# A change to a kernel

A Trainium2 kernel in Tile for eight cores. Each change is traced through the code before it is run; then its result is given, and at the end why.

## The inputs

From the reference program:

~~~python
kernel_name = 'mk_adj_preln_d4_adj_256_f066d0'
~~~

The reference program's inputs, by name, type and shape, before any split over the cores:

~~~text
x: bfloat16 [128, 64, 256]
adj: bfloat16 [64, 64]
L0_gnn_Wg0: bfloat16 [256, 256]
L0_gnn_bg0: bfloat16 [256]
L0_gnn_Wg1: bfloat16 [256, 256]
L0_gnn_bg1: bfloat16 [256]
L0_gnn_Wih: bfloat16 [4, 1024, 256]
L0_gnn_Whh: bfloat16 [4, 1024, 256]
L0_gnn_bih: bfloat16 [4, 1024]
L0_gnn_bhh: bfloat16 [4, 1024]
L1_gnn_W1: bfloat16 [512, 256]
L1_gnn_b1: bfloat16 [512]
L1_gnn_g1: bfloat16 [512]
L1_gnn_be1: bfloat16 [512]
L1_gnn_W2: bfloat16 [256, 512]
L1_gnn_b2: bfloat16 [256]
L1_gnn_g2: bfloat16 [256]
L1_gnn_be2: bfloat16 [256]
L2_gnn_W: bfloat16 [3, 256, 256]
L2_gnn_bias: bfloat16 [256]
L3_gnn_Wqkv: bfloat16 [256, 768]
L3_gnn_Wo: bfloat16 [256, 256]
~~~

## The kernel

This version passes the check below.

~~~python
from concourse import bass, mybir
from concourse.libnrt import logical_to_physical_core_id
from concourse.masks import make_identity
from concourse.replica_groups import CoreAddress, get_dma_mask_from_physical
AX = ("core_a", "core_b", "hbm")
F32 = mybir.dt.float32
BF = mybir.dt.bfloat16
ACT = mybir.ActivationFunctionType
ALU = mybir.AluOpType
GROUPS = [list(range(8))]
T = 64
NT = 8
EPS = 1e-5
BIG = 1e30
def input_shard_spec():
    return {
        "x": (AX, None, None),
        "L0_gnn_Wih": (None, AX, None),
        "L0_gnn_Whh": (None, AX, None),
    }
def kernel(tc, ins, outs):
    nc = tc.nc
    PE, DVE, SC, PO = nc.tensor, nc.vector, nc.scalar, nc.gpsimd
    out = outs[0]
    with (
        tc.sbuf_pool(name="const", bufs=1) as cp,
        tc.sbuf_pool(name="work", bufs=1) as wp,
        tc.sbuf_pool(name="rot", bufs=4) as rp,
        tc.psum_pool(name="ps", bufs=8) as pp,
    ):
        def bank(name="bank"):
            return pp.tile([128, 512], F32, name=name, tag="bank")
        def bankb(name="bankb"):
            return pp.tile([128, 1024], BF, name=name, tag="bank")
        ENG = mybir.EngineType
        startup = tc.manual_schedule(engines={ENG.PE, ENG.Activation, ENG.DVE, ENG.SP})
        startup.__enter__()
        SC.preload_act_table_set("sigmoid_and_others")
        xb = wp.tile([128, NT, 256], BF, name="xb")
        xsrc = ins["x"][:, :, :].rearrange("(n two) t d -> (two t) n d", two=2)
        wnat = wp.tile([128, 2, 4, 256], BF, name="wnat")
        nc.sync.dma_start(out=wnat[:, 0, 0:2], in_=ins["L0_gnn_Wih"][0:2].rearrange("p g k -> g p k"))
        nc.sync.dma_start(out=xb[:, 0:2], in_=xsrc[:, 0:2])
        nc.sync.dma_start(out=wnat[:, 1, 1:2], in_=ins["L0_gnn_Whh"][1:2].rearrange("p g k -> g p k"))
        warm = wp.tile([128, 512], BF, name="warm")
        DVE.memset(warm[:], 0.0)
        abd = cp.tile([128, 128], BF, name="abd")
        DVE.memset(abd[:], 0.0)
        nc.scalar.dma_start(out=abd[0:64, 0:64], in_=ins["adj"][:, :])
        nc.scalar.dma_start(out=abd[64:128, 64:128], in_=ins["adj"][:, :])
        bb = cp.tile([32, 2, 128], BF, name="bb")
        nc.scalar.dma_start(out=bb[:, 0], in_=ins["L0_gnn_bih"][:, :].rearrange("p (c f) -> (p c) f", f=128))
        nc.scalar.dma_start(out=bb[:, 1], in_=ins["L0_gnn_bhh"][:, :].rearrange("p (c f) -> (p c) f", f=128))
        def load(name, shape, src, eng=None):
            t = cp.tile(shape, BF, name=name)
            (eng or nc.sync).dma_start(out=t[:], in_=src)
            return t
        nc.sync.dma_start(out=xb[:, 2:4], in_=xsrc[:, 2:4])
        wg0 = load("wg0", [128, 2, 256], ins["L0_gnn_Wg0"][:, :].rearrange("(k p) o -> p k o", p=128))
        bg0 = load("bg0", [1, 256], ins["L0_gnn_bg0"][:].unsqueeze(0))
        nc.sync.dma_start(out=xb[:, 4:8], in_=xsrc[:, 4:8])
        wg1 = load("wg1", [128, 2, 256], ins["L0_gnn_Wg1"][:, :].rearrange("(k p) o -> p k o", p=128))
        bg1 = load("bg1", [1, 256], ins["L0_gnn_bg1"][:].unsqueeze(0))
        nc.sync.dma_start(out=wnat[:, 0, 2:4], in_=ins["L0_gnn_Wih"][2:4].rearrange("p g k -> g p k"))
        nc.sync.dma_start(out=wnat[:, 1, 2:4], in_=ins["L0_gnn_Whh"][2:4].rearrange("p g k -> g p k"))
        idf = cp.tile([128, 128], F32, name="idf")
        make_identity(nc, idf[:])
        idb = cp.tile([128, 128], BF, name="idb")
        DVE.tensor_copy(idb[:], idf[:])
        ones = cp.tile([128, 128], BF, name="ones")
        DVE.memset(ones[:], 1.0)
        epst = cp.tile([128, 1], F32, name="epst")
        DVE.memset(epst[:], EPS)
        def keep_warm(n, rhs=None):
            ps = bank()
            for _ in range(n):
                PE.matmul(ps[:], warm[:, 0:128], warm[:] if rhs is None else rhs, start=True, stop=True)
        keep_warm(10)
        wmine = [wp.tile([128, 768], BF, name="wm0"), wp.tile([128, 1024], BF, name="wm1")]
        wall = [wp.tile([128, 8, 768], BF, name="wall0", tag="big0", padded_shape=[128, 8, 1024]), wp.tile([128, 8, 1024], BF, name="wall1", tag="big1")]
        wcol = {}
        for ti, keys in ((0, ((0, 0), (1, 0), (1, 1))), (1, ((2, 0), (2, 1), (3, 0), (3, 1)))):
            for i, (p, m) in enumerate(keys):
                for kh in range(2):
                    wcol[p, m, kh] = (ti, (2 * i + kh) * 128)
        def share(ti):
            items = [(k, v[1]) for k, v in wcol.items() if v[0] == ti]
            ps = bankb()
            for (p, m, kh), c in items:
                PE.transpose(ps[:, c : c + 128], wnat[:, m, p, kh * 128 : (kh + 1) * 128], idb[:])
            n = 128 * len(items)
            (DVE.tensor_copy if ti else SC.copy)(wmine[ti][:], ps[:, 0:n])
            with tc.collective(replica_groups=GROUPS, shared_outs=[wall[ti][:]], sems=1) as cc:
                (recv,) = cc.sems
                cc.remote_dma_broadcast_einops(wall[ti][:], wmine[ti][:], remote_sem=recv, repeat="R p f -> S p R f")
                cc.wait_inc(recv, 16, acquire=[wall[ti][:]])
        share(0)
        keep_warm(2)
        adjT = cp.tile([128, 128], BF, name="adjT")
        pt = bankb()
        PE.transpose(pt[:, 0:128], abd[:], idb[:])
        rs = cp.tile([1, 2, 128], BF, name="rs")
        pr = bank()
        DVE.tensor_copy(adjT[:], pt[:, 0:128])
        def adj_prep():
            keep_warm(3)
            PE.matmul(pr[0:1, 0:128], ones[:, 0:1], adjT[:], start=True, stop=True)
            SC.copy(rs[0:1, 0], pr[0:1, 0:128])
            SC.copy(rs[0:1, 1], pr[0:1, 0:128])
            keep_warm(3)
        mhalf = cp.tile([128, 2], F32, name="mhalf")
        PO.memset(mhalf[:], -0.5)
        def ln_stats(xin, on_pool=False):
            st = rp.tile([128, 2, 6], F32, name="lnst")
            mv = rp.tile([128, 2, 2], F32, name="lnmv")
            for j in range(2):
                DVE.bn_stats(st[:, j], xin[:, j])
                DVE.bn_aggr(mv[:, j], st[:, j])
            rstd = rp.tile([128, 2], F32, name="lnr")
            if on_pool:
                PO.tensor_scalar_add(rstd[:], mv[:, :, 1], EPS)
                PO.tensor_tensor(rstd[:], rstd[:], mhalf[:], ALU.pow)
                return mv, rstd
            SC.activation(rstd[:], mv[:, :, 1], ACT.Ln, bias=epst[:])
            SC.activation(rstd[:], rstd[:], ACT.Exp, scale=-0.5)
            return mv, rstd
        def ln_center(xs, mv, dst):
            for j in range(2):
                DVE.tensor_scalar(dst[:, j], xs[:, j], mv[:, j, 0:1], 0.0, ALU.subtract, ALU.max)
        def scaled(mat, rstd, width, eng):
            outm = rp.tile([128, 2, width], BF, name="scm", tag=f"scm{width}")
            for j in range(2):
                eng.tensor_scalar_mul(outm[:, j], mat, rstd[:, j : j + 1])
            return outm
        def run(gens, skew):
            live, todo, r = [], list(gens), 0
            while todo or live:
                if todo and r % skew == 0:
                    live.append(todo.pop(0))
                for gen in list(live):
                    try:
                        next(gen)
                    except StopIteration:
                        live.remove(gen)
                r += 1
        X0 = wp.tile([128, 2, 1024], BF, name="X0")
        def agg(src, rhs):
            dst = rp.tile([128, 2, 256], BF, name="agd", tag="agd")
            for fh, evac in ((0, DVE.tensor_copy), (1, SC.copy)):
                ps = bank()
                for j in range(2):
                    PE.matmul(ps[:, j * 128 : (j + 1) * 128], src[:, j, fh * 128 : (fh + 1) * 128], rhs(j), start=True, stop=True)
                evac(dst[:, fh], ps[:, 0:256])
            return dst
        def gnn(u):
            xs = xb[:, 2 * u : 2 * u + 2]
            mv, rstd = ln_stats(xs, True)
            yield
            hn = rp.tile([128, 2, 256], BF, name="hn")
            ln_center(xs, mv, hn)
            if u == 0:
                adj_prep()
            yield
            ar = scaled(adjT[:], rstd, 128, DVE)
            a1 = agg(hn, lambda j: ar[:, j])
            if u == 0:
                keep_warm(3)
            yield
            ps = bank()
            for j in range(2):
                o = ps[:, j * 256 : (j + 1) * 256]
                for kh in range(2):
                    PE.matmul(o, a1[:, kh, j * 128 : (j + 1) * 128], wg0[:, kh], start=(j == 0 and kh == 0), stop=False, skip_group_check=True)
            PE.matmul(ps[:], rs[0:1, 0], bg0[0:1].unsqueeze(1).broadcast_to([1, 2, 256]), start=False, stop=True, skip_group_check=True)
            h1 = rp.tile([128, 2, 256], BF, name="h1")
            SC.activation(h1[:].rearrange("p a b -> p (a b)"), ps[:], ACT.Relu)
            yield
            a2 = agg(h1, lambda j: adjT[:])
            yield
            ps = bank()
            for oh in range(2):
                o = ps[:, oh * 256 : (oh + 1) * 256]
                for kh in range(2):
                    PE.matmul(o, wg1[:, kh, oh * 128 : (oh + 1) * 128], a2[:, kh], start=(kh == 0), stop=False)
                PE.matmul(o, bg1[0:1, oh * 128 : (oh + 1) * 128], rs[0:1, 0:2].rearrange("p a b -> p (a b)"), start=False, stop=True)
            SC.activation(X0[:, :, u * 256 : (u + 1) * 256], ps[:].rearrange("p (a b) -> p a b", a=2), ACT.Relu)
            yield
        run([gnn(u) for u in range(4)], 1)
        bias = cp.tile([128, 32], F32, name="bias")
        pb = bank()
        for i in range(2):
            PE.matmul(pb[:, 0:32], bb[:, i], idb[0:32, 0:32], start=(i == 0), stop=(i == 1))
        bias_ready = DVE.tensor_copy(bias[:], pb[:, 0:32])
        startup.__exit__(None, None, None)
        with tc.issue_after(bias_ready.ins):
            share(1)
        def late(name, shape, src):
            t = cp.tile(shape, BF, name=name)
            flat = t[:] if len(shape) == 2 else t[:].rearrange({3: "p a b -> p (a b)", 4: "p a b c -> p (a b c)"}[len(shape)])
            PO.tensor_copy(flat[0:1, 0:1], wall[1][0:1, 0, 0:1])
            nc.sync.dma_start(out=t[:], in_=src)
            return t
        w1n = late("w1n", [128, 4, 256], ins["L1_gnn_W1"][:, :].rearrange("(c p) d -> p c d", p=128))
        w2n = late("w2n", [128, 2, 512], ins["L1_gnn_W2"][:, :].rearrange("(c p) d -> p c d", p=128))
        wqkv = late("wqkv", [128, 2, 768], ins["L3_gnn_Wqkv"][:, :].rearrange("(c p) d -> p c d", p=128))
        won = late("won", [128, 2, 256], ins["L3_gnn_Wo"][:, :].rearrange("(c p) d -> p c d", p=128))
        wl2 = late("wl2", [128, 3, 2, 256], ins["L2_gnn_W"][:, :, :].rearrange("k (c p) d -> p k c d", p=128))
        b2r = cp.tile([1, 256], BF, name="b2r")
        nc.sync.dma_start(out=b2r[:], in_=ins["L2_gnn_bias"][:].unsqueeze(0))
        gbn = cp.tile([12, 128], BF, name="gbn")
        nc.sync.dma_start(out=gbn[0:4], in_=ins["L1_gnn_g1"][:].rearrange("(c f) -> c f", f=128))
        nc.sync.dma_start(out=gbn[4:8], in_=ins["L1_gnn_be1"][:].rearrange("(c f) -> c f", f=128))
        nc.sync.dma_start(out=gbn[8:10], in_=ins["L1_gnn_g2"][:].rearrange("(c f) -> c f", f=128))
        nc.sync.dma_start(out=gbn[10:12], in_=ins["L1_gnn_be2"][:].rearrange("(c f) -> c f", f=128))
        def wT(p, m, blk, kh):
            ti, c = wcol[p, m, kh]
            return wall[ti][:, blk, c : c + 128]
        H = wp.tile([128, 2, 16, T], BF, name="H")
        GI, GF, GG, GO = 0, 1, 2, 3
        last_tanh = [None]
        last_mm = [None]
        def lstm_step(p, s, b0, b1, xview, hprev, cst, hout):
            nw = T // p
            nb = b1 - b0
            N = nb * nw
            gates = [GI, GG, GF, GO] if s else [GI, GG, GO]
            act = {}
            for ga in gates:
                gt = rp.tile([128, 2, N], BF, name=f"g{ga}_{p}", tag=f"g{ga}", bufs=2, padded_shape=[128, 2, 512])
                act[ga] = gt
                per = 2 if 2 * N <= 512 else 1
                for h0_ in range(0, 2, per):
                    ps = bank()
                    first = True
                    todo = []
                    for m, rhs in ((0, xview), (1, hprev)):
                        if rhs is None:
                            continue
                        for hh in range(per):
                            for kh in range(2):
                                todo.append((m, hh, kh, rhs))
                    for i, (m, hh, kh, rhs) in enumerate(todo):
                        blk = ga * 2 + h0_ + hh
                        last_mm[0] = PE.matmul(
                            ps[:, hh * N : (hh + 1) * N], wT(p - 1, m, blk, kh), rhs(kh),
                            start=(i == 0), stop=(i == len(todo) - 1), skip_group_check=True,
                        )
                    for hh in range(per):
                        blk = ga * 2 + h0_ + hh
                        SC.activation(
                            gt[:, h0_ + hh], ps[:, hh * N : (hh + 1) * N],
                            ACT.Tanh if ga == GG else ACT.Sigmoid,
                            bias=bias[:, (p - 1) * 8 + blk : (p - 1) * 8 + blk + 1],
                        )
            c = rp.tile([128, 2, N], BF, name=f"c_{p}", tag="c", bufs=4, padded_shape=[128, 2, 512])
            if s:
                t1 = rp.tile([128, 2, N], BF, name=f"t1_{p}", tag="t1", bufs=2, padded_shape=[128, 2, 512])
                DVE.tensor_mul(t1[:], act[GI][:], act[GG][:])
                t2 = rp.tile([128, 2, N], BF, name=f"t2_{p}", tag="t2", bufs=2, padded_shape=[128, 2, 512])
                DVE.tensor_mul(t2[:], act[GF][:], cst[:])
                DVE.tensor_add(c[:], t1[:], t2[:])
            else:
                DVE.tensor_mul(c[:], act[GI][:], act[GG][:])
            th = rp.tile([128, 2, N], BF, name=f"th_{p}", tag="th", bufs=2, padded_shape=[128, 2, 512])
            last_tanh[0] = SC.activation(th[:], c[:], ACT.Tanh)
            hout(act[GO], th)
            return c
        def lstm(p, groups):
            nw = T // p
            state = [None] * len(groups)
            hp = [None] * len(groups)
            for s in range(p):
                for gi, (b0, b1) in enumerate(groups):
                    nb = b1 - b0
                    N = nb * nw
                    if p == 1:
                        def xview(kh, b0=b0, b1=b1):
                            return X0[:, kh, b0 * T : b1 * T]
                    else:
                        def xview(kh, b0=b0, b1=b1):
                            return H[:, kh, b0:b1, s : s + p * (nw - 1) + 1 : p]
                    hv = None
                    if s:
                        def hv(kh, t=hp[gi]):
                            return t[:, kh]
                    if s == p - 1:
                        def hout(o, th, b0=b0, b1=b1, nb=nb):
                            for kh in range(2):
                                dst = H[:, kh, b0:b1, p - 1 : p - 1 + p * (nw - 1) + 1 : p]
                                DVE.tensor_mul(
                                    dst, o[:, kh].rearrange("q (b w) -> q b w", b=nb),
                                    th[:, kh].rearrange("q (b w) -> q b w", b=nb),
                                )
                    else:
                        ht = rp.tile([128, 2, N], BF, name=f"h_{p}", tag="h", bufs=4, padded_shape=[128, 2, 256])
                        def hout(o, th, ht=ht):
                            DVE.tensor_mul(ht[:], o[:], th[:])
                    state[gi] = lstm_step(p, s, b0, b1, xview, hv, state[gi], hout)
                    if s < p - 1:
                        hp[gi] = ht
        two = [(0, 8), (8, 16)]
        lstm(1, two)
        lstm(2, two)
        with tc.issue_after(bias_ready.ins):
            An = cp.tile([128, 128], F32, name="An")
            DVE.tensor_add(An[:], abd[:], idf[:])
            AnT = cp.tile([128, 128], F32, name="AnT")
            DVE.tensor_add(AnT[:], adjT[:], idf[:])
            deg = cp.tile([128, 4], F32, name="deg")
            DVE.reduce_sum(deg[:, 0:1], An[:], axis=mybir.AxisListType.X)
            DVE.reduce_sum(deg[:, 1:2], AnT[:], axis=mybir.AxisListType.X)
            dg = cp.tile([128, 128], F32, name="dg")
            DVE.tensor_mul(dg[:], An[:], idf[:])
            DVE.reduce_sum(deg[:, 2:3], dg[:], axis=mybir.AxisListType.X)
            DVE.tensor_add(deg[:, 3:4], deg[:, 0:1], deg[:, 1:2])
            DVE.tensor_sub(deg[:, 3:4], deg[:, 3:4], deg[:, 2:3])
            dinv = cp.tile([128, 1], F32, name="dinv")
            PO.tensor_tensor(dinv[:], deg[:, 3:4], mhalf[:, 0:1], ALU.pow)
            DVE.tensor_scalar_mul(dg[:], idf[:], dinv[:])
            ps = bank()
            PE.matmul(ps[:, 0:128], An[:], dg[:], start=True, stop=True)
            AhT = cp.tile([128, 128], BF, name="AhT")
            DVE.tensor_scalar_mul(AhT[:], ps[:, 0:128], dinv[:])
            amask = cp.tile([128, 3, 128], BF, name="amask")
            DVE.tensor_mul(amask[:, 0], adjT[:], idb[:])
            PO.affine_select(out=amask[:, 1], in_=adjT[:], compare_op=ALU.is_gt, fill=0.0, base=0, pattern=[[-1, 128]], channel_multiplier=1)
            PO.affine_select(out=amask[:, 2], in_=adjT[:], compare_op=ALU.is_gt, fill=0.0, base=0, pattern=[[1, 128]], channel_multiplier=-1)
            nmask = cp.tile([128, 128], BF, name="nmask")
            DVE.tensor_scalar_mul(nmask[:], abd[:], -1.0)
            DVE.memset(nmask[64:128, 0:64], BIG)
            PO.affine_select(out=nmask[:], in_=nmask[:], compare_op=ALU.is_ge, fill=BIG, base=0, pattern=[[-1, 128]], channel_multiplier=1)
        w1T = cp.tile([128, 2, 512], BF, name="w1T")
        for dk in range(2):
            ps = bankb()
            for c in range(4):
                PE.transpose(ps[:, c * 128 : (c + 1) * 128], w1n[:, c, dk * 128 : (dk + 1) * 128], idb[:])
            DVE.tensor_copy(w1T[:, dk], ps[:, 0:512])
        w2T = cp.tile([128, 4, 256], BF, name="w2T")
        ps = bankb()
        for hk in range(4):
            for c in range(2):
                PE.transpose(ps[:, hk * 256 + c * 128 : hk * 256 + (c + 1) * 128], w2n[:, c, hk * 128 : (hk + 1) * 128], idb[:])
        DVE.tensor_copy(w2T[:].rearrange("p a b -> p (a b)"), ps[:])
        gb = cp.tile([128, 12], F32, name="gb")
        psb = bankb()
        PE.transpose(psb[:, 0:12], gbn[:], idb[0:12, 0:12])
        DVE.tensor_copy(gb[:], psb[:, 0:12])
        lstm(3, two)
        wqkT = cp.tile([128, 3, 2, 256], BF, name="wqkT")
        for m in range(3):
            ps = bankb()
            for ck in range(2):
                for ih in range(2):
                    PE.transpose(ps[:, ck * 256 + ih * 128 : ck * 256 + (ih + 1) * 128], wqkv[:, ih, m * 256 + ck * 128 : m * 256 + (ck + 1) * 128], idb[:])
            DVE.tensor_copy(wqkT[:, m].rearrange("p a b -> p (a b)"), ps[:, 0:512])
        Mneg = cp.tile([128, 2, 256], BF, name="Mneg")
        Wvo = cp.tile([128, 2, 256], BF, name="Wvo")
        ps = bank()
        for ih in range(2):
            for ck in range(2):
                PE.matmul(ps[:, ih * 256 : (ih + 1) * 256], wqkT[:, 0, ck, ih * 128 : (ih + 1) * 128], wqkT[:, 1, ck], start=(ck == 0), stop=(ck == 1))
        DVE.tensor_scalar_mul(Mneg[:].rearrange("p a b -> p (a b)"), ps[:], -1.0 / 16.0)
        ps = bank()
        for ih in range(2):
            for ck in range(2):
                PE.matmul(ps[:, ih * 256 : (ih + 1) * 256], wqkT[:, 2, ck, ih * 128 : (ih + 1) * 128], won[:, ck], start=(ck == 0), stop=(ck == 1))
        DVE.tensor_copy(Wvo[:].rearrange("p a b -> p (a b)"), ps[:])
        lstm(4, two)
        with tc.issue_after(last_tanh[0].ins):
            SC.preload_act_table_set("natural_log_exp_and_others")
        with tc.issue_after(last_mm[0].ins):
            keep_warm(8)
        Hf = H[:].rearrange("p k b t -> p k (b t)")
        x1b = wp.tile([128, NT, 256], BF, name="x1b")
        ag = wp.tile([128, 2, 1024], BF, name="ag")
        z1 = wp.tile([128, 4, 1024], BF, name="z1")
        st1 = wp.tile([128, 4, 2, 6], F32, name="st1")
        def flat(t):
            return t.rearrange("p a b -> p (a b)")
        def tok_residual(xs, feat, u):
            ps = bank()
            PE.matmul(ps[:], idb[:], flat(xs), start=True, stop=False, skip_group_check=True)
            n = 0
            for j in range(2):
                tt = 2 * u + j
                for kh in range(2):
                    n += 1
                    PE.matmul(ps[:, j * 256 + kh * 128 : j * 256 + (kh + 1) * 128], feat(kh, tt), idb[:], start=False, stop=(n == 4), skip_group_check=True)
            return ps
        def l1(u):
            ps = tok_residual(xb[:, 2 * u : 2 * u + 2], lambda kh, tt: Hf[:, kh, tt * 128 : (tt + 1) * 128], u)
            xs = x1b[:, 2 * u : 2 * u + 2]
            SC.activation(flat(xs), ps[:], ACT.Copy)
            mv, rstd = ln_stats(xs)
            keep_warm(3, flat(xs))
            yield
            hn = rp.tile([128, 2, 256], BF, name="hn")
            ln_center(xs, mv, hn)
            ar = scaled(AhT[:], rstd, 128, DVE)
            yield
            ps = bank()
            for fh in range(2):
                for j in range(2):
                    PE.matmul(ps[:, fh * 256 + j * 128 : fh * 256 + (j + 1) * 128], hn[:, j, fh * 128 : (fh + 1) * 128], ar[:, j], start=True, stop=True)
            SC.copy(ag[:, :, u * 256 : (u + 1) * 256], ps[:].rearrange("p (a b) -> p a b", a=2))
            yield
            if u % 2:
                g = u // 2
                for c in range(4):
                    ps = bank()
                    for dk in range(2):
                        last_mm[0] = PE.matmul(ps[:], w1T[:, dk, c * 128 : (c + 1) * 128], ag[:, dk, g * 512 : (g + 1) * 512], start=(dk == 0), stop=(dk == 1))
                    DVE.bn_stats(st1[:, c, g], ps[:])
                    SC.activation(z1[:, c, g * 512 : (g + 1) * 512], ps[:], ACT.Copy)
                    yield
        run([l1(u) for u in range(4)], 1)
        def bn_exchange(st, nblk, goff, name):
            mine = wp.tile([128, nblk, 3], F32, name=f"mine{name}")
            PO.memset(mine[:], 1.0)
            for c in range(nblk):
                DVE.bn_aggr(mine[:, c, 1:3], flat(st[:, c]))
            ev = wp.tile([128, 8, nblk * 3], F32, name=f"ev{name}")
            with tc.collective(replica_groups=GROUPS, shared_outs=[ev[:]], sems=1) as cc:
                (recv,) = cc.sems
                cc.remote_dma_broadcast_einops(ev[:], flat(mine[:]), remote_sem=recv, repeat="R p f -> S p R f")
                cc.wait_inc(recv, 16, acquire=[ev[:]])
            gm = wp.tile([128, nblk, 2], F32, name=f"gm{name}")
            for c in range(nblk):
                DVE.bn_aggr(gm[:, c], ev[:, :, c * 3 : c * 3 + 3])
            r = wp.tile([128, nblk], F32, name=f"rs{name}")
            SC.activation(r[:], gm[:, :, 1], ACT.Ln, bias=epst[:])
            SC.activation(r[:], r[:], ACT.Exp, scale=-0.5)
            s = wp.tile([128, nblk], F32, name=f"sc{name}")
            nsh = wp.tile([128, nblk], F32, name=f"ns{name}")
            sh = wp.tile([128, nblk], F32, name=f"sh{name}")
            DVE.tensor_mul(s[:], r[:], gb[:, goff : goff + nblk])
            DVE.tensor_mul(nsh[:], gm[:, :, 0], s[:])
            DVE.tensor_sub(sh[:], gb[:, goff + nblk : goff + 2 * nblk], nsh[:])
            DVE.tensor_sub(nsh[:], nsh[:], gb[:, goff + nblk : goff + 2 * nblk])
            return s, sh, nsh
        with tc.issue_after(last_mm[0].ins):
            keep_warm(16)
        s1, sh1, nsh1 = bn_exchange(st1, 4, 0, "a")
        z2ps = []
        st2 = wp.tile([128, 2, 2, 6], F32, name="st2")
        for g in range(2):
            gs = slice(g * 512, (g + 1) * 512)
            for c in range(4):
                if c == 3:
                    SC.activation(z1[:, c, gs], z1[:, c, gs], ACT.Relu, bias=sh1[:, c : c + 1], scale=s1[:, c : c + 1])
                else:
                    DVE.tensor_scalar(z1[:, c, gs], z1[:, c, gs], s1[:, c : c + 1], nsh1[:, c : c + 1], ALU.mult, ALU.max)
            for o in range(2):
                ps = bank()
                for c in range(4):
                    last_mm[0] = PE.matmul(ps[:], w2T[:, c, o * 128 : (o + 1) * 128], z1[:, c, gs], start=(c == 0), stop=(c == 3))
                DVE.bn_stats(st2[:, o, g], ps[:])
                z2ps.append((o, g, ps))
        with tc.issue_after(last_mm[0].ins):
            keep_warm(14)
        s2, sh2, _ = bn_exchange(st2, 2, 8, "b")
        z2 = wp.tile([128, 2, 1024], BF, name="z2")
        for o, g, ps in z2ps:
            dst = z2[:, o, g * 512 : (g + 1) * 512]
            if o:
                SC.activation(dst, ps[:], ACT.Identity, bias=sh2[:, o : o + 1], scale=s2[:, o : o + 1])
            else:
                DVE.tensor_scalar(dst, ps[:], s2[:, o : o + 1], sh2[:, o : o + 1], ALU.mult, ALU.add)
        gbig = [wp.tile([128, 2, 8, 512], BF, name=f"gath{i}", tag=f"big{i}") for i in range(2)]
        gath = [gbig[u // 2][:, u % 2] for u in range(4)]
        osrc = out[:, :, :].rearrange("(r n two) t d -> (two t) r n d", two=2, r=8)
        def send(u, mine):
            for arm in tc.SwitchCoreId([ENG.Pool, ENG.SP], n=256):
                rank = arm.logical % 8
                first = arm.logical - rank
                cores = [logical_to_physical_core_id(first + r, arm.node_id_4) for r in range(8)]
                root = CoreAddress.from_physical(cores[0])
                masks = [get_dma_mask_from_physical(c, cores[0]) for c in cores]
                cc.remote_dma(gath[u][:, rank], mine, remote_sem=cc.sems[u], pid=root.pnc, routing_id=root.rid, dma_engine_mask=masks[rank])
                if rank == 0:
                    cc.wait_inc(cc.sems[u], sum(m.bit_count() for m in masks), acquire=[gath[u]])
                    for n in range(2):
                        nc.sync.dma_start(out=osrc[:, :, 2 * u + n], in_=gath[u][:, :, n * 256 : (n + 1) * 256])
        am = flat(amask[:])
        def tail(u):
            ps = tok_residual(x1b[:, 2 * u : 2 * u + 2], lambda kh, tt: z2[:, kh, tt * 128 : (tt + 1) * 128], u)
            x2 = rp.tile([128, 2, 256], BF, name="x2")
            SC.activation(flat(x2[:]), ps[:], ACT.Copy)
            mv, rstd = ln_stats(x2)
            yield
            hn = rp.tile([128, 2, 256], BF, name="hn")
            ln_center(x2, mv, hn)
            ar = scaled(am, rstd, 384, DVE)
            yield
            gk = rp.tile([128, 2, 2, 384], BF, name="gk", bufs=2)
            for j in range(2):
                for fh in range(2):
                    ps = bank()
                    PE.matmul(ps[:, 0:384], hn[:, j, fh * 128 : (fh + 1) * 128], ar[:, j], start=True, stop=True)
                    (DVE.tensor_copy if fh and not j else SC.copy)(gk[:, j, fh], ps[:, 0:384])
            yield
            ps = bank()
            PE.matmul(ps[:], idb[:], flat(x2[:]), start=True, stop=False, skip_group_check=True)
            for j in range(2):
                o = ps[:, j * 256 : (j + 1) * 256]
                for k in range(3):
                    for fh in range(2):
                        PE.matmul(o, gk[:, j, fh, k * 128 : (k + 1) * 128], wl2[:, k, fh], start=False, stop=False, skip_group_check=True)
                PE.matmul(o, ones[0:1, :], b2r[:], start=False, stop=(j == 1), skip_group_check=True)
            x3 = rp.tile([128, 2, 256], BF, name="x3")
            SC.activation(flat(x3[:]), ps[:], ACT.Copy)
            mv, rstd = ln_stats(x3)
            yield
            hn = rp.tile([128, 2, 256], BF, name="hn")
            ln_center(x3, mv, hn)
            dr = scaled(idb[:], rstd, 128, DVE)
            yield
            ps = bank()
            for fh in range(2):
                for j in range(2):
                    PE.matmul(ps[:, fh * 256 + j * 128 : fh * 256 + (j + 1) * 128], hn[:, j, fh * 128 : (fh + 1) * 128], dr[:, j], start=True, stop=True)
            hT = rp.tile([128, 2, 256], BF, name="hT")
            SC.copy(flat(hT[:]), ps[:])
            yield
            ps = bank()
            for oh in range(2):
                for kh in range(2):
                    PE.matmul(ps[:, oh * 256 : (oh + 1) * 256], Mneg[:, kh, oh * 128 : (oh + 1) * 128], hT[:, kh], start=(kh == 0), stop=(kh == 1))
            gT = rp.tile([128, 2, 256], BF, name="gT")
            SC.copy(flat(gT[:]), ps[:])
            ps = bank()
            for j in range(2):
                for kh in range(2):
                    PE.matmul(ps[:, j * 256 : (j + 1) * 256], hT[:, kh, j * 128 : (j + 1) * 128], Wvo[:, kh], start=(kh == 0), stop=(kh == 1))
            V = rp.tile([128, 2, 256], BF, name="V")
            SC.copy(flat(V[:]), ps[:])
            yield
            ps = bank()
            for j in range(2):
                o = ps[:, j * 128 : (j + 1) * 128]
                for kh in range(2):
                    PE.matmul(o, gT[:, kh, j * 128 : (j + 1) * 128], hT[:, kh, j * 128 : (j + 1) * 128], start=(kh == 0), stop=False)
                PE.matmul(o, idb[:], nmask[:], start=False, stop=True)
            nmax = rp.tile([128, 2], F32, name="nmax")
            DVE.tensor_reduce(nmax[:], ps[:, 0:256].rearrange("p (a b) -> p a b", a=2), axis=mybir.AxisListType.X, op=ALU.min)
            pe = rp.tile([128, 2, 128], BF, name="pexp")
            rsum = rp.tile([128, 2], F32, name="rsum")
            for j in range(2):
                SC.activation(pe[:, j], ps[:, j * 128 : (j + 1) * 128], ACT.Exp, bias=nmax[:, j : j + 1], scale=-1.0, accum_out=rsum[:, j : j + 1])
            rinv = rp.tile([128, 2], F32, name="rinv")
            DVE.reciprocal(rinv[:], rsum[:])
            yield
            ps = bankb()
            for j in range(2):
                PE.transpose(ps[:, j * 128 : (j + 1) * 128], pe[:, j], idb[:])
            peT = rp.tile([128, 2, 128], BF, name="peT")
            DVE.tensor_copy(flat(peT[:]), ps[:, 0:256])
            yield
            ps = bank()
            for j in range(2):
                PE.matmul(ps[:, j * 256 : (j + 1) * 256], peT[:, j], V[:, j], start=True, stop=True)
            ob = rp.tile([128, 2, 256], BF, name="ob")
            for j in range(2):
                DVE.scalar_tensor_tensor(ob[:, j], ps[:, j * 256 : (j + 1) * 256], rinv[:, j : j + 1], x3[:, j], ALU.mult, ALU.add)
            send(u, flat(ob[:]))
            yield
        with tc.collective(replica_groups=GROUPS, shared_outs=[t[:] for t in gbig], sems=4, alternate_barrier_sems=True) as cc:
            run([tail(u) for u in range(4)], 2)
~~~

## The check

Each version is built for the chip and then run in the instruction-level simulator with its race detector on. The run must end, and the outputs must be finite and agree with the reference within bounds. A version can fail by a data race, a semaphore race, a deadlock, NaN or inf, wrong values, a read of memory that it has not written, or a refusal by the build. The simulator fills memory that was never written with NaN and refuses most reads of bytes that still belong to an earlier tile. Tile gives a tile its slot at its first write; tiles of one tag take their slots in the order in which the code first writes them, while other ready work may be reordered; a deadlock over slots is found when the kernel is built. The race detector takes semaphore waits and drains, with what follows from them, as order. Queue order serves between TensorE's matmuls and transposes, except in the row-tile case below; on another engine it does not order a compute instruction's write after an earlier compute instruction's read, whatever the distance. It also counts as data races, when nothing orders them, two engines on one PSUM bank and 32-partition quadrant, reads included; two matmuls from different row tiles of one tiling mode into one bank and quadrant; and two Pool instructions in which different Q7 cores both read or both write the same 16 partitions, the cores being counted from each operand's start partition. A wait on an engine's compute instruction covers its earlier compute instructions. Most reads of SBUF or PSUM bytes last written under another tensor's name are refused, padding included.

## Change 1, to the kernel above

~~~diff
--- before.py
+++ after.py
@@ -26,10 +26,19 @@
         tc.sbuf_pool(name="const", bufs=1) as cp,
         tc.sbuf_pool(name="work", bufs=1) as wp,
         tc.sbuf_pool(name="rot", bufs=4) as rp,
-        tc.psum_pool(name="ps", bufs=8) as pp,
+        tc.psum_pool(name="ps", bufs=2) as pp,
     ):
+        fixed = pp.tile([128, 6, 512], F32, name="fixed", tag="fixed", bufs=1)
+        turn = {"all": 0, "gate": 0}
+        only_rotating = [False]
+        def gate_bank():
+            turn["gate"] += 1
+            return fixed[:, turn["gate"] % 6]
         def bank(name="bank"):
-            return pp.tile([128, 512], F32, name=name, tag="bank")
+            turn["all"] += 1
+            if only_rotating[0] or turn["all"] % 4 == 0:
+                return pp.tile([128, 512], F32, name=name, tag="bank")
+            return gate_bank()
         def bankb(name="bankb"):
             return pp.tile([128, 1024], BF, name=name, tag="bank")
         ENG = mybir.EngineType
@@ -225,33 +234,32 @@
             N = nb * nw
             gates = [GI, GG, GF, GO] if s else [GI, GG, GO]
             act = {}
+            idx = (p - 1) * 8
             for ga in gates:
                 gt = rp.tile([128, 2, N], BF, name=f"g{ga}_{p}", tag=f"g{ga}", bufs=2, padded_shape=[128, 2, 512])
                 act[ga] = gt
-                per = 2 if 2 * N <= 512 else 1
-                for h0_ in range(0, 2, per):
-                    ps = bank()
-                    first = True
-                    todo = []
-                    for m, rhs in ((0, xview), (1, hprev)):
-                        if rhs is None:
-                            continue
-                        for hh in range(per):
-                            for kh in range(2):
-                                todo.append((m, hh, kh, rhs))
-                    for i, (m, hh, kh, rhs) in enumerate(todo):
-                        blk = ga * 2 + h0_ + hh
+                func = ACT.Tanh if ga == GG else ACT.Sigmoid
+                todo = [(m, kh, rhs) for m, rhs in ((0, xview), (1, hprev)) if rhs is not None for kh in range(2)]
+                if p == 1:
+                    for hh in range(2):
+                        ps = gate_bank()
+                        blk = ga * 2 + hh
+                        for i, (m, kh, rhs) in enumerate(todo):
+                            last_mm[0] = PE.matmul(ps, wT(0, m, blk, kh), rhs(kh), start=(i == 0), stop=(i == len(todo) - 1))
+                        SC.activation(gt[:, hh], ps, func, bias=bias[:, blk : blk + 1])
+                    continue
+                ps = gate_bank()
+                b2 = bias[:, idx + ga * 2 : idx + ga * 2 + 2]
+                (PO if ga in (GF, GO) else DVE).tensor_copy(
+                    ps[:, 0 : 2 * N].rearrange("q (a n) -> q a n", a=2), b2.unsqueeze(2).broadcast_to([128, 2, N])
+                )
+                for i, (m, kh, rhs) in enumerate(todo):
+                    for hh in range(2):
                         last_mm[0] = PE.matmul(
-                            ps[:, hh * N : (hh + 1) * N], wT(p - 1, m, blk, kh), rhs(kh),
-                            start=(i == 0), stop=(i == len(todo) - 1), skip_group_check=True,
+                            ps[:, hh * N : (hh + 1) * N], wT(p - 1, m, ga * 2 + hh, kh), rhs(kh),
+                            start=False, stop=(i == len(todo) - 1), skip_group_check=True,
                         )
-                    for hh in range(per):
-                        blk = ga * 2 + h0_ + hh
-                        SC.activation(
-                            gt[:, h0_ + hh], ps[:, hh * N : (hh + 1) * N],
-                            ACT.Tanh if ga == GG else ACT.Sigmoid,
-                            bias=bias[:, (p - 1) * 8 + blk : (p - 1) * 8 + blk + 1],
-                        )
+                SC.activation(gt[:], ps[:, 0 : 2 * N].rearrange("q (a n) -> q a n", a=2), func)
             c = rp.tile([128, 2, N], BF, name=f"c_{p}", tag="c", bufs=4, padded_shape=[128, 2, 512])
             if s:
                 t1 = rp.tile([128, 2, N], BF, name=f"t1_{p}", tag="t1", bufs=2, padded_shape=[128, 2, 512])
@@ -299,6 +307,7 @@
                     if s < p - 1:
                         hp[gi] = ht
         two = [(0, 8), (8, 16)]
+        only_rotating[0] = True
         lstm(1, two)
         lstm(2, two)
         with tc.issue_after(bias_ready.ins):
@@ -366,6 +375,7 @@
                 PE.matmul(ps[:, ih * 256 : (ih + 1) * 256], wqkT[:, 2, ck, ih * 128 : (ih + 1) * 128], won[:, ck], start=(ck == 0), stop=(ck == 1))
         DVE.tensor_copy(Wvo[:].rearrange("p a b -> p (a b)"), ps[:])
         lstm(4, two)
+        only_rotating[0] = False
         with tc.issue_after(last_tanh[0].ins):
             SC.preload_act_table_set("natural_log_exp_and_others")
         with tc.issue_after(last_mm[0].ins):
~~~

### Trace

1. The diff, hunk by hunk.
 - Hunk 1: pool `ps` goes from 8 to 2 buffers. A six-bank tile `fixed` (tag "fixed", bufs=1) appears. `gate_bank()` cycles over its banks, and `bank()` takes three of every four from `fixed` unless `only_rotating[0]`.
 - Hunk 2: `lstm_step` gets a separate `p == 1` path, one bank per half gate. For `p > 1`, the bias is copied into PSUM by `PO` or `DVE`, matmuls use `start=False`, and one activation covers both halves without a bias.
 - Hunk 3: `only_rotating[0] = True` before `lstm(1, two)`.
 - Hunk 4: `only_rotating[0] = False` after `lstm(4, two)`.

2. Space. `fixed` is 6 × 512 × 4 = 12288 bytes per partition, six banks. Tag "bank" holds two slots of 2048 bytes, and a `bankb` tile of 1024 BF16 is also 2048. The total is 16384 bytes, exactly the eight banks of 2 KiB that PSUM has. It fits.

3. Does `bank()` return something callers can still use? `fixed[:, k]` is a [128, 512] view, and callers write `ps[:]`, `ps[:, 0:256]` or `pr[0:1, 0:128]`, all valid on a view. Each view begins on a bank boundary, so every matmul output remains inside one bank. Closed.

4. Do long-lived banks survive the new rotation? `keep_warm(10)` is turn 1 (fixed bank 1), `keep_warm(2)` turn 2 (bank 2), `pr = bank()` turn 3 (bank 3). `adj_prep` first calls `keep_warm(3)`, turn 4, which is rotating. `PE.matmul(pr[0:1, 0:128], ...)` comes next, and both `SC.copy` reads follow it before the second `keep_warm(3)`. Nothing takes bank 3 between that write and those reads. Closed by `SC.copy(rs[0:1, 1], pr[0:1, 0:128])`.

5. Could `z2ps` lose data? It retains four banks across `keep_warm(14)`, so five consecutive `bank()` calls are involved. At least one in four goes to the rotating tag. Of five calls, three or four go to `fixed`, all different modulo 6. If two are rotating (calls 1 and 5), they are two different slots of tag "bank", which has two. No retained bank is overwritten before the reads in the `z2` loop. In `tail`, each `ps` is consumed before the next yield. Closed.

6. Could two slots deadlock in the `only_rotating` region? In the w1T loop each `bankb` is drained by `DVE.tensor_copy` before the second next tile is written. `w2T`, `gb`, `wqkT`, `Mneg` and `Wvo` follow the same pattern: transposes or matmuls, then one evacuation. The evacuation does not need a later tile of the tag. No cycle is seen.

7. The `p == 1` path. N = 8 × 64 = 512, so `ps` is filled whole. `todo` has two entries (m=0, kh 0 and 1) since `hprev` is None. i=0 carries `start=True`, i=1 `stop=True`. `gt[:, hh]` is [128, 512]. Calls: 2 groups × 3 gates × 2 halves = 12, so every one of the six banks is visited twice. The bias index `blk` equals the old `(p - 1) * 8 + blk` at p=1. Correct.

8. The seeded path: does `start=False` add to the bias? The Trainium skill's PSUM page says that VectorE writes leave the written bits alone and that a matmul without the first flag accumulates only where the bit is set. The twelve calls of step 7 set the bits of all 512 columns in all 128 partitions of all six banks. From there until `only_rotating[0] = False`, other users draw from tag "bank", so no start clears bits in `fixed`. The page warns that a seed other than 0 is overwritten if the bit is clear; here it is not clear. Every p > 1 group uses columns 0 to 2N: 512 at p=2, 336 at p=3 (nw = 21, N = 168), 256 at p=4. The sums are therefore right if the seed arrives.

9. Shapes of the seed. `b2` is `bias[:, idx + ga*2 : +2]`, [128, 2], broadcast to [128, 2, N]. The destination is `ps[:, 0 : 2 * N]` rearranged to [128, 2, N]. Both are FP32, so the 4-byte rule for PSUM writes is met. At p=4, ga=3: idx 24 + 6 = 30, ending at 32, the last column. In range. `bias` was written by `bias_ready` before. Closed.

10. Who performs the seed? `(PO if ga in (GF, GO) else DVE).tensor_copy(ps..., ...)` with `PO = nc.gpsimd` and `ps = gate_bank()`, a view of a tile in `tc.psum_pool`. First trip with p > 1: `lstm(2, two)`, s=0, gates `[GI, GG, GO]`. GI (0) and GG (2) go to `DVE`, which is legal. GO (3) goes to `PO`: a GpSimd copy whose output is a PSUM bank. With s=1, GF (1) does so as well.

11. Is that operand legal? The Trainium skill's PSUM page states that GpSimd has no PSUM read or write port, and that a GpSimd operation with a PSUM operand fails the back end's verifier. Is there any route by which Tile would move the copy? Engine choice applies to `nc.any`; here the engine is named explicitly as `nc.gpsimd`. The branch is a plain Python expression on `ga`, so it is reached on every build. Not closed: an illegal operand.

12. Other `PO` uses for comparison: `PO.memset(mhalf[:])`, `PO.tensor_tensor(dinv[:], ...)` and the `affine_select` calls touch only `cp`, `rp` or `wp` tiles in SBUF. The seed is the only Pool access to PSUM.

13. Remaining points. The activation of `p > 1` reads [128, 2, N] from one bank into `gt[:]`, same shape. Its omitted bias is already in the sum. Matmul, copy and activation on one bank belong to the same tile and are ordered by Tile's bank tracking. No further fault is found.

14. Weighing. The bank budget, the written bits and the rotation hold together. The certain fault is the Pool copy into PSUM, first met at gate GO of `lstm(2, two)`, s=0. It depends on no schedule and comes at build time, ahead of any run. The forecast is a refusal by the build.

Verdict before the run: the build refuses it (chance of passing: 3 in 100).

### Result

The version was refused by the build.

~~~text
ValueError: I-487 (InstTensorCopy): outs[0], tensor 'fixed_106', is in PSUM, which the Pool engine (nc.gpsimd) cannot read or write, and the compiler refuses it. Issue this instruction on nc.vector or nc.scalar, or give it a tensor in SBUF
~~~

## Why change 1 failed

Another version passed the same check. Against the failing version:

~~~diff
--- before.py
+++ after.py
@@ -250,7 +250,7 @@
                     continue
                 ps = gate_bank()
                 b2 = bias[:, idx + ga * 2 : idx + ga * 2 + 2]
-                (PO if ga in (GF, GO) else DVE).tensor_copy(
+                (SC.copy if ga == GO else DVE.tensor_copy)(
                     ps[:, 0 : 2 * N].rearrange("q (a n) -> q a n", a=2), b2.unsqueeze(2).broadcast_to([128, 2, N])
                 )
                 for i, (m, kh, rhs) in enumerate(todo):
~~~

The fault is the seed copy in `lstm_step`: `(PO if ga in (GF, GO) else DVE).tensor_copy(` writes `ps`, and `ps = gate_bank()` is a view of `fixed`, allocated from `tc.psum_pool`. `PO` is `nc.gpsimd`. The `p == 1` path leaves by `continue`, so `lstm(1, two)` never seeds. In `lstm(2, two)` at s=0 the gates are `[GI, GG, GO]`. GI and GG go to `DVE`; GO is the first to reach `PO`, and GF follows at s=1. The message names an `InstTensorCopy`, output `fixed_106`, in PSUM, on the Pool engine. It does not name the gate; by code order it is likely GO.

The rule comes from the message and from the Trainium skill's PSUM page, which agree: GpSimd can neither read nor write PSUM. The engine is written out, so no automatic engine choice can move the copy.

The replacement line `(SC.copy if ga == GO else DVE.tensor_copy)(` cures it. GO goes to ScalarE and GF to VectorE, both of which may write 4-byte elements to PSUM, and destination and bias are `F32`. In the kernel before the change the bias was an operand of `SC.activation`, and Pool never touched PSUM.

On a chip. The build refuses this version, so no program exists and nothing reaches a chip.

The trace in hindsight. The forecast was right, by the right cause. Steps 10 and 11 decided it: the gate list puts GO on `PO` first, and `PO` has no route to PSUM. Recounted: 12288 + 4096 = 16384 bytes, 12 calls in `lstm(1, two)`, and 2N of 512, 336 and 256 all hold.

The message settles only the engine. Step 6 ended on "No cycle is seen", and steps 5 and 8 argued rotation and written bits; the refused version was not run, so none of these was tested by it. The repair keeps that bank scheme and the `start=False` seeding and passed the check, which shows them sound in the simulator only. The trace named no second fault.

To carry over. When a change moves a write into PSUM, resolve each engine alias and conditional for every value that reaches it, and check that none selects `nc.gpsimd`.
